# Macaron transformer block with ternary gated feed-forward passes and causal grouped-query attention

A Trainium2 kernel in Tile, and a series of changes to it. Each change is traced through the code, then its result is given.

The kernel keeps all of x in the `NSB` SBUF tiles `xs` and runs on each a ternary-weight gated FFN, causal grouped-query attention, and the same FFN again. The FFN weights are loaded as F32 into the three `raw` tiles, turned into ternary F16 tiles `tu`, `tg` and `td`, and the `raw` tiles are then reused as the query buffers `QS`. The list `f` holds the FFN steps with the weight preparation inserted by position, and five further chains hold normalisation, loads, softmax peaks, exponents and weighted sums, and projections. `run` takes steps only from the front of each chain, by the `issued` names and lags, so the order in which it calls them is the program order. Tile adds the semaphores and hands out the slots: eight PSUM banks under "ps" and one to four slots for each SBUF tag.

## The inputs

The reference program's inputs, by name, type and shape:

~~~text
L0_attn_x: float32 [16, 256, 256]
L0_attn_Wq: float32 [16, 256, 16]
L0_attn_bq: float32 [16, 16]
L0_attn_Wk: float32 [4, 256, 16]
L0_attn_bk: float32 [4, 16]
L0_attn_Wv: float32 [4, 256, 16]
L0_attn_bv: float32 [4, 16]
L0_ffn_W_up: float32 [1024, 256]
L0_ffn_W_gate: float32 [1024, 256]
L0_ffn_W_down: float32 [256, 1024]
~~~

## The kernel

This version passes the check below.

~~~python
from contextlib import ExitStack
import concourse.bass as bass
import concourse.tile as tile
from concourse import mybir
from concourse.masks import make_identity
from concourse._compat import with_exitstack
F32 = mybir.dt.float32
F16 = mybir.dt.float16
BF16 = mybir.dt.bfloat16
I32 = mybir.dt.int32
AF = mybir.ActivationFunctionType
ALU = mybir.AluOpType
AX = mybir.AxisListType
PSUM = bass.MemoryType.PSUM
DRAM = bass.MemoryType.DRAM
P = 128
LN_EPS = 1e-5
TERNARY_EPS = 1e-8
MASK = 61440.0
QTOP = 2.0**12
MROW = 2.0**15
WTOP = 2.0**14
ENG_U = "vvvv"
ENG_G = "vapa"
ENG_D = "aaaa"
NUF = "000000"
NWF = "404000"
AHEAD = 6
SILU = 4
LAG_NORM = 7.0
DOWN_AT = 3
DOWN_GAP = 2
LAG_DOWN = 3.0
NACT = 2
NCUT = 4
PINF = 0
NW4 = 0
PRE = 0
USUM = 1
GSUM = 0
PING = 0
HPU = 0
GFIRST = 0
PINF1 = 0
TDA = 1
PINK = 1
KM = 2
KV = 12
PINA = 0
PINM = 1
PINT = 0
NWARM = 12
NWARM2 = 0
NWARM3 = 0
GCUT = 0
NACT0 = 2
EARLY_F = 3
EARLY_A = 2
LAG_LOAD0 = 12.0
LAG_ROWS0 = 5.0
HP_PARTS = 1000
HP_CAUSAL = 0
HP_NORM = 0
HP_FFN = 0
C1 = 1
C2 = 4
C3 = 5
TD = 6
DR = 6
DS = 2
PM = 9
LAG_NORM0 = 10.0
DOWN_AT0 = 5
DOWN_GAP0 = 1
GU = 1
QKV_LEAD = 11
LAG_ANORM = 6.0
LAG_LOAD = 12.0
GAP_PEAK = 1.0
PEAKS = 2
LAG_PARTS = 1.5
LAG_ROWS = 4.0
G1 = 1
G2 = 1
G3 = 1
GAP_EXP = 1.0
LAG_MAX = 5.0
LAG_PROB = 3.0
PACE = 1.2
PACE_START = 10.0
NORM = 1024.0
@with_exitstack
def macaron_kernel(
    ctx: ExitStack,
    tc: tile.TileContext,
    x: bass.AP,
    w_upT: bass.AP,
    w_gateT: bass.AP,
    w_downT: bass.AP,
    w_qkv: bass.AP,
    b_qkv: bass.AP,
    out: bass.AP,
):
    nc = tc.nc
    B, S, E = x.shape
    F = w_upT.shape[1]
    G, D = 4, 16
    H = E // D
    EC, FC = E // P, F // P
    TT = 512 // P
    NSB = B * S // 512
    NP = 4
    KP = NP * D
    KR = KP + 32
    U = S // 4
    PLAIN, EVEN, ODD = range(3)
    scale = 1.0 / D**0.5
    assert S == 2 * P and H * D == E
    x_t = x.rearrange("(n s) (t p) e -> n p (s t) e", s=2, t=2)
    out_t = out.rearrange("(n s) (t p) e -> n p (s t) e", s=2, t=2)
    const = ctx.enter_context(tc.tile_pool(name="const", bufs=1))
    small = ctx.enter_context(tc.tile_pool(name="small", bufs=4))
    psum = ctx.enter_context(tc.tile_pool(name="psum", bufs=8, space=PSUM))
    def bank(shape, name, dtype=F32):
        t = psum.tile([P, 2048 // mybir.dt.size(dtype)], dtype, tag="ps", name=name)
        n = 1
        for d in shape[1:]:
            n *= d
        v = t[: shape[0], :n]
        if len(shape) == 3:
            v = v.rearrange("p (a b) -> p a b", a=shape[1])
        elif len(shape) == 4:
            v = v.rearrange("p (a b c) -> p a b c", a=shape[1], b=shape[2])
        return v
    xs = [const.tile([P, TT, E], F32, tag=f"x{n}", name=f"x{n}") for n in range(NSB)]
    tu = const.tile([P, EC, F], F16, tag="tu", name="tu")
    tg = const.tile([P, EC, F], F16, tag="tg", name="tg")
    td = const.tile([P, FC, E], F16, tag="td", name="td")
    bqkv = const.tile([P, 3], F32, tag="bqkv", name="bqkv")
    wparts = const.tile([P, 2, EC, 3 * P], F16, tag="wparts", name="wparts")
    unscale = const.tile([P, 3], F32, tag="unscale", name="unscale")
    exp_scale = const.tile([P, 1], F32, tag="exp_scale", name="exp_scale")
    fp = ctx.enter_context(tc.tile_pool(name="fp", bufs=3))
    ap_ = ctx.enter_context(tc.tile_pool(name="ap", bufs=2))
    NBUF = 3
    NVAL = 3
    raw = [const.tile([P, H * S // 2], F32, tag=f"Qs{i}", name=f"Qs{i}") for i in range(NBUF)]
    wu = raw[0].rearrange("p (c f) -> p c f", c=EC)
    wg = raw[1].rearrange("p (c f) -> p c f", c=EC)
    wd = raw[2].rearrange("p (c e) -> p c e", c=FC)
    QS = [r.bitcast(F16).rearrange("p (t h q) -> p t h q", t=2, h=H) for r in raw]
    wqkv = ap_.tile([P, 3, 512], F32, tag="pT", name="wqkv", bufs=4)[:, :EC, : 3 * P]
    def load_x(n):
        nc.sync.dma_start(xs[n], x_t[n])
    load_x(0)
    for w, w_t in ((wu, w_upT), (wg, w_gateT)):
        for i in range(NCUT if w is wu or GCUT else 1):
            nn = NCUT if w is wu or GCUT else 1
            cut = slice(i * F // nn, (i + 1) * F // nn)
            nc.sync.dma_start(w[:, :, cut], w_t.rearrange("(c p) f -> p c f", p=P)[:, :, cut])
    load_x(1)
    nc.sync.dma_start(wd, w_downT.rearrange("(c p) e -> p c e", p=P))
    def load_rest():
        nc.sync.dma_start(wqkv, w_qkv.rearrange("(c p) f -> p c f", p=P))
        nc.sync.dma_start(bqkv, b_qkv)
        for n in range(2, NSB):
            load_x(n)
    ident = const.tile([P, P], F32, tag="ident", name="ident")
    make_identity(nc, ident)
    identh = const.tile([P, P], F16, tag="identh", name="identh")
    nc.vector.tensor_copy(identh, ident)
    ones = const.tile([P, P], F32, tag="ones", name="ones")
    nc.vector.memset(ones, 1.0)
    neg_half = const.tile([P, TT], F32, tag="neg_half", name="neg_half")
    nc.vector.memset(neg_half, -0.5)
    def warm(n, name):
        if n:
            pw = bank([P, P], f"warm_{name}")
            for _ in range(n):
                nc.tensor.matmul(pw, ones, ones, start=True, stop=True)
    warm(NWARM, "start")
    def pin(yes, ins):
        if yes:
            tc.keep_in_program_order(ins)
    box = {}
    lnp = ctx.enter_context(tc.tile_pool(name="lnp", bufs=2))
    hp = ctx.enter_context(tc.tile_pool(name="hp", bufs=2))
    dram = ctx.enter_context(tc.tile_pool(name="dram", bufs=2, space=DRAM))
    Ks = [const.tile([KR + 3, G, 3, S], F16, tag=f"ks{i}", name=f"ks{i}") for i in range(NBUF)]
    VT = [const.tile([P, TT, G, 32], F32, tag=f"vt{i}", name=f"vt{i}") for i in range(NVAL)]
    def constant_rows():
        c = ap_.tile([P, 2, 1536], F16, tag="pT", name="constant_rows", bufs=4)
        k, v = c[:, 0, : 3 * S], c[:, 1, :P]
        nc.gpsimd.memset(k[KP:KR], 0.0)
        ku = k[KP:KR].rearrange("p (v u k) -> p v u k", v=3, k=U)
        for which, base in ((EVEN, 0), (ODD, 32)):
            nc.gpsimd.affine_select(
                out=ku[:, which], in_=ku[:, which], pattern=[[0, S // U], [-1, U]],
                compare_op=ALU.is_ge, fill=-MASK, base=base, channel_multiplier=1,
            )
        nc.gpsimd.memset(k[KR : KR + 3], -MROW)
        nc.gpsimd.memset(v[KP:KR], 0.0)
        vj = v[KP:KR].rearrange("p (j b) -> p j b", b=4)
        nc.gpsimd.affine_select(
            out=vj, in_=vj, pattern=[[1, 32], [0, 4]], compare_op=ALU.not_equal,
            fill=MASK, base=0, channel_multiplier=-1,
        )
        for to in Ks:
            nc.sync.dma_start(
                to[KP : KR + 3].rearrange("p g v k -> p g (v k)"),
                k[KP : KR + 3].unsqueeze(1).to_broadcast([KR + 3 - KP, G, 3 * S]),
            )
        box["queries"] = v
    def constant_values():
        for v in VT:
            nc.gpsimd.memset(v, 0.0)
            nc.gpsimd.memset(v[:, :, :, D : D + 1], 1.0)
    def constant_queries():
        for to in QS:
            nc.sync.dma_start(
                to[KP:KR].rearrange("p t h q -> p (t h) q"),
                box["queries"][KP:KR].unsqueeze(1).to_broadcast([32, 2 * H, P]),
            )
    def ternary_sums(w, name):
        if name == "d":
            cuts = [(w[:, : FC // 2], 1), (w[:, FC // 2 :], 1)]
        elif name == "u" or GCUT:
            fq = F // NCUT
            cuts = [(w[:, :, i * fq : (i + 1) * fq], 0 if i % 2 == 0 and not USUM else 1) for i in range(NCUT - 1)]
            h = fq // 2
            cuts += [(w[:, :, (NCUT - 1) * fq : (NCUT - 1) * fq + h], 0), (w[:, :, (NCUT - 1) * fq + h :], 1)]
        else:
            cuts = [(w[:, : EC // 2], GSUM), (w[:, EC // 2 :], 1)]
        part = small.tile([P, len(cuts)], F32, tag="part", name=f"part_{name}")
        for i, (piece, on_scalar) in enumerate(cuts):
            if on_scalar:
                junk = fp.tile([P] + list(piece.shape[1:]), F16, tag="th", name=f"junk_{name}_{i}")
                nc.scalar.activation(junk, piece, AF.Abs, accum_out=part[:, i : i + 1])
            else:
                pin(PING and name == "g", nc.vector.tensor_reduce(
                    part[:, i : i + 1], piece, AX.XY, ALU.add, apply_absolute_value=True
                ))
        return part
    def ternary_scale(w, name, part):
        n = w.shape[1] * w.shape[2]
        allsum = bank([P, part.shape[1]], f"allsum_{name}")
        nc.tensor.matmul(allsum, ones, part, start=True, stop=True)
        tot = small.tile([P, 1], F32, tag="tot", name=f"tot_{name}")
        nc.vector.tensor_reduce(tot, allsum, AX.X, ALU.add)
        s = const.tile([P, 1], F32, tag=f"s_{name}", name=f"s_{name}")
        nc.vector.tensor_scalar(s, tot, 1.0 / (P * n), TERNARY_EPS, ALU.mult, ALU.add)
        hi = small.tile([P, 1], F32, tag="hi", name=f"hi_{name}")
        nc.vector.tensor_scalar(hi, s, 0.5, None, ALU.mult)
        lo = small.tile([P, 1], F32, tag="lo", name=f"lo_{name}")
        nc.vector.tensor_scalar(lo, s, -0.5, None, ALU.mult)
        return s, hi, lo
    def ternary_piece(wi, ti, hi, lo, name):
        engine = {"u": ENG_U, "g": ENG_G, "d": ENG_D}[name[0]][int(name[1])]
        dn = fp.tile([P] + list(wi.shape[1:]), BF16, tag="th", name=f"dn_{name}")
        if engine == "a":
            nc.scalar.activation(dn, wi, AF.Relu, bias=lo, scale=-1.0)
            nc.scalar.activation(dn, dn, AF.Sign)
        else:
            by = nc.gpsimd if engine == "p" else nc.vector
            pin(PINT and engine == "v", by.tensor_scalar(dn, wi, lo, None, ALU.is_lt))
        nc.vector.scalar_tensor_tensor(ti, wi, hi, dn, ALU.is_gt, ALU.subtract)
    def norm_stages(n, name, factor, finish, early=False):
        xn = lnp.tile([P, TT, E], F32, tag="xn", name=f"xn_{name}", bufs=1)
        mv = small.tile([P, TT, nc.vector.BN_AGGR_DIM], F32, tag="mv", name=f"mv_{name}")
        rstd = small.tile([P, TT], F32, tag="rstd", name=f"rstd_{name}")
        def stats():
            st = small.tile([P, TT, nc.vector.BN_STATS_DIM], F32, tag="st", name=f"st_{name}")
            for t in range(TT):
                pin(PINA if name[0] == "a" else PINF1 if name in ("f0_1", "f0_2") else PINF if name[:2] == "f0" else 0, nc.vector.bn_stats(st[:, t, :], xs[n][:, t, :]))
            for t in range(TT):
                nc.vector.bn_aggr(mv[:, t, :], st[:, t, :])
            ve = small.tile([P, TT], F32, tag="ve", name=f"ve_{name}")
            nc.vector.tensor_scalar(
                ve, mv[:, :, 1], LN_EPS, 1.0 / (factor * factor), ALU.add, ALU.mult
            )
            nc.gpsimd.tensor_tensor(rstd, ve, neg_half, ALU.pow)
        def normalize():
            on_scalar = 2 if name in ("first", "second") else NACT0 if early else NACT
            shift = small.tile([P, TT], F32, tag="shift", name=f"shift_{name}")
            nc.vector.scalar_tensor_tensor(shift, mv[:, :, 0], -1.0, rstd, ALU.mult, ALU.mult)
            for t in range(TT):
                if t < on_scalar:
                    nc.scalar.activation(
                        xn[:, t, :], xs[n][:, t, :], AF.Identity,
                        bias=shift[:, t : t + 1], scale=rstd[:, t : t + 1],
                    )
                else:
                    nc.vector.tensor_scalar(
                        xn[:, t, :], xs[n][:, t, :], mv[:, t, 0:1], rstd[:, t : t + 1],
                        ALU.subtract, ALU.mult,
                    )
        return [stats, normalize] + [lambda f=f: f(xn) for f in finish]
    def ffn_norm(n, name, tag="xT", early=False):
        parts = lnp.tile([P, 2, EC, TT, P], F16, tag="xparts", name=f"xparts_{name}")
        xT = lnp.tile([P, 2 * EC * TT, P], F16, tag=tag, name=f"xT_{name}", bufs=2 if tag == "xT" else 1)
        def high(xn):
            nc.scalar.copy(parts[:, 0].rearrange("p c t e -> p t c e"), xn.rearrange("p t (c e) -> p t c e", c=EC))
        def low(xn):
            nc.gpsimd.tensor_tensor(
                parts[:, 1].rearrange("p c t e -> p t c e"),
                xn.rearrange("p t (c e) -> p t c e", c=EC),
                parts[:, 0].rearrange("p c t e -> p t c e"), ALU.subtract,
            )
            nc.sync.dma_start(xT, parts.rearrange("p a c t e -> p (a c t e)"), transpose=True)
        view = xT.rearrange("p (a c t) q -> p a c (t q)", a=2, c=EC)
        return view, norm_stages(n, name, NORM, [high, low], early)
    def early_norm(n, name):
        xT = lnp.tile([P, 2 * EC * TT, P], F16, tag="xT", name=f"xT_{name}")
        view = xT.rearrange("p (a c t) q -> p a c (t q)", a=2, c=EC)
        def transposed(xn):
            for c in range(EC):
                pt = bank([P, TT, P], f"xt_{name}_{c}")
                for t in range(TT):
                    nc.tensor.transpose(pt[:, t, :], xn[:, t, c * P : (c + 1) * P], ident)
                p2 = pt.rearrange("p t q -> p (t q)")
                nc.scalar.copy(view[:, 0, c, :], p2)
                nc.vector.tensor_tensor(view[:, 1, c, :], p2, view[:, 0, c, :], ALU.subtract)
        return view, norm_stages(n, name, NORM, [transposed])
    waiting = []
    def later(k, fn):
        waiting.append([k, fn])
    def urgent(yes, fn):
        if not yes:
            return fn
        def wrapped(*args):
            with tc.high_priority(yes):
                fn(*args)
        return wrapped
    def tick():
        nonlocal waiting
        due = []
        keep = []
        for w in waiting:
            w[0] -= 1
            (due if w[0] <= 0 else keep).append(w)
        waiting = keep
        for w in due:
            w[1]()
    def stagger(stages, gaps=None):
        at = 0
        for i, s in enumerate(stages):
            if i == 0:
                s()
            else:
                at += gaps[i - 1] if gaps else 1
                later(at, s)
    scales = {}
    ffn_ready = {}
    def ffn_prepare(key):
        n, p = key
        if key == order[1]:
            view, stages = early_norm(n, "second")
        else:
            view, stages = ffn_norm(n, f"f{p}_{n}", early=p == 0 and n < EARLY_F)
        ffn_ready[key] = view
        return stages
    hidden = {}
    half_done = {}
    def products(key, f, w, acc):
        for c in range(EC):
            for a in range(2):
                nc.tensor.matmul(
                    acc, w[:, c, f * P : (f + 1) * P], ffn_ready[key][:, a, c, :],
                    start=(c == 0 and a == 0), stop=(c == EC - 1 and a == 1),
                )
    def ffn_up(key, f):
        name = f"{key[1]}_{key[0]}_{f}"
        if key == order[0] and f < 6:
            warm(int(NUF[f]), f"u{f}")
        up = bank([P, 512], f"u_{name}")
        products(key, f, tu, up)
        half_done[key, f] = up
    def ffn_unit(key, f):
        n, p = key
        name = f"{p}_{n}_{f}"
        if f == 0:
            hidden[key] = hp.tile([P, FC, 2, 512], F16, tag="hT", name=f"hT_{p}_{n}")
        hT = hidden[key]
        if (key, f) not in half_done:
            ffn_up(key, f)
        up = half_done.pop((key, f))
        gate = bank([P, 512], f"g_{name}")
        if key == order[0] and f < 6:
            warm(int(NWF[f]), f"g{f}")
        products(key, f, tg, gate)
        th = fp.tile([P, 512], F32, tag="th", name=f"th_{name}")
        h = fp.tile([P, 512], F32, tag="h", name=f"h_{name}")
        if key in order[:SILU]:
            nc.scalar.activation(th, up, AF.Silu, scale=scales["one_u"])
            nc.vector.scalar_tensor_tensor(h, gate, scales["per_u"], th, ALU.mult, ALU.mult)
        else:
            nc.scalar.activation(th, up, AF.Tanh, scale=scales["half_u"])
            nc.vector.scalar_tensor_tensor(th, th, 1.0, up, ALU.add, ALU.mult)
            nc.vector.scalar_tensor_tensor(
                h, gate, 0.25 / (NORM * NORM), th, ALU.mult, ALU.mult
            )
        def split():
            nc.scalar.copy(hT[:, f, 0, :], h)
            nc.gpsimd.tensor_tensor(hT[:, f, 1, :], h, hT[:, f, 0, :], ALU.subtract)
        later(1, urgent(HP_FFN, split))
    def ffn_down(key, t):
        n, p = key
        hT = hidden[key]
        acc = bank([P, E], f"d_{p}_{n}_{t}")
        for f in range(FC):
            for a in range(2):
                nc.tensor.matmul(
                    acc, hT[:, f, a, t * P : (t + 1) * P], td[:, f, :],
                    start=(f == 0 and a == 0), stop=(f == FC - 1 and a == 1),
                )
        xt = xs[n][:, t, :]
        nc.vector.scalar_tensor_tensor(xt, acc, scales["out"], xt, ALU.mult, ALU.add)
        if p == 1:
            nc.sync.dma_start(out_t[n][:, t, :], xt)
    made = {}
    def attention_prepare(n):
        view, stages = ffn_norm(n, f"a_{n}", "xTa", n < EARLY_A)
        made[n] = {"xT": view}
        return stages
    def project(n, j):
        xT = made[n]["xT"]
        ps = bank([P, 512], f"qkv_{n}_{j}")
        terms = [(a, b, c) for a, b in ((0, 0), (0, 1), (1, 0)) for c in range(EC)]
        for i, (a, b, c) in enumerate(terms):
            nc.tensor.matmul(
                ps, wparts[:, a, c, j * P : (j + 1) * P], xT[:, b, c, :],
                start=(i == 0), stop=(i == len(terms) - 1),
            )
        rows = P if j < 2 else G * D
        full = ap_.tile([P, 512], F32, tag="full", name=f"full_{n}_{j}")
        sp = ap_.tile([P, 2, 512], F16, tag="sp", name=f"sp_{n}_{j}")
        if j < 2:
            to = full.rearrange("p (t j b) -> p t j b", t=TT, b=4)
            src = ps.rearrange("p (t b j) -> p t j b", t=TT, b=4)
        else:
            to, src = full, ps
        nc.scalar.activation(
            to, src, AF.Identity, bias=bqkv[:, j : j + 1], scale=unscale[:, j : j + 1]
        )
        if j == 2:
            made[n]["full"] = full
            dr = dram.tile([KP, G, 512], F16, tag="kd", name=f"kd_{n}")
            made[n]["kd"] = dr
        else:
            dr = dram.tile([KP, H // 2, 512], F16, tag=f"qd{j}", name=f"qd{j}_{n}")
            made[n][f"qd{j}"] = dr
        high = sp[:, 0].rearrange("p (t j b) -> p t j b", t=TT, b=4) if j < 2 else sp[:, 0]
        nc.vector.tensor_scalar(
            high[:rows], src[:rows], unscale[:rows, j : j + 1], bqkv[:rows, j : j + 1], ALU.mult, ALU.add
        )
        def last():
            nc.gpsimd.tensor_tensor(sp[:rows, 1, :], full[:rows], sp[:rows, 0, :], ALU.subtract)
            v = dr.rearrange("(r d) h t -> (d h) r t", r=NP)
            src = sp[:rows]
            if j < 2:
                nc.sync.dma_start(v[:, 0:2], src)
                nc.sync.dma_start(v[:, 2:4], src)
            else:
                for r in range(2):
                    nc.sync.dma_start(
                        v[:, 2 * r : 2 * r + 2], src[:, r : r + 1, :].to_broadcast([rows, 2, 512])
                    )
        later(1, last)
    def values(n):
        vT = made[n]["full"]
        pv = bank([P, TT, G, D], f"v_{n}")
        for t in range(TT):
            nc.tensor.transpose(
                pv[:, t].rearrange("p g d -> p (g d)"),
                vT[G * D :, t * P : (t + 1) * P], ident[G * D :, G * D :],
            )
        nc.vector.tensor_copy(VT[n % NVAL][:, :, :, 0:D], pv)
    def load(q):
        n, s = divmod(q, 2)
        Qs, k = QS[q % NBUF], Ks[q % NBUF][0:KP]
        made[n][s] = Qs
        for j in range(2):
            for t in range(2):
                nc.sync.dma_start(
                    Qs[0:KP, t, j * H // 2 : (j + 1) * H // 2, :],
                    made[n][f"qd{j}"][:, :, s * S + t * P : s * S + (t + 1) * P],
                )
        src = made[n]["kd"][:, :, s * S : (s + 1) * S]
        for which in range(3):
            nc.sync.dma_start(k[:, :, which, :], src)
    peaks = {}
    def peak(q, u):
        n, s = divmod(q, 2)
        Qs = made[n][s].rearrange("p t h (j b) -> p t (h j) b", b=4)
        if u == 0:
            peaks[q] = small.tile([P, 10, 8], F32, tag="tops", name=f"tops_{q}", bufs=2)
        sc = bank([P, 8, U], f"s_{q}_{u}")
        k = Ks[q % NBUF][0:KR]
        def scores(at, g, b):
            c, odd = divmod(b, 2)
            for which, first, n in ((PLAIN, 0, c), (ODD if odd else EVEN, c, 1)):
                if n:
                    nc.tensor.matmul(
                        sc[:, at : at + n, :], Qs[0:KR, b // 4, g * P : (g + 1) * P, b % 4],
                        k[:, g, which, first * U : (first + n) * U], start=True, stop=True,
                    )
                at += n
        if u < 8:
            g, odd = divmod(u, 2)
            scores(0, g, 6 + odd)
            scores(4, g, 4 + odd)
            scores(7, g, odd)
        else:
            for i in range(4):
                scores(2 * i, 2 * (u - 8) + i // 2, 2 + i % 2)
        nc.vector.tensor_reduce(peaks[q][:, u, :], sc, AX.X, ALU.max)
    def peak_parts(q):
        tops = peaks.pop(q)
        pm = bank([P, 2, G * 8], f"peak_{q}")
        pk = pm[:, 0].rearrange("p (t g b) -> p t g b", t=2, g=G)
        each = tops[:, 0:8, :].rearrange("p (g e) k -> p g e k", g=G)
        pairs = tops[:, 8:10, :].rearrange("p a (g e k) -> p (a g) e k", g=2, e=2)
        nc.vector.tensor_reduce(pk[:, 1, :, 2:4], each[:, :, :, 0:4], AX.X, ALU.max)
        nc.vector.tensor_reduce(pk[:, 1, :, 0:2], each[:, :, :, 4:7], AX.X, ALU.max)
        nc.vector.tensor_reduce(pk[:, 0, :, 2:4], pairs, AX.X, ALU.max)
        nc.vector.tensor_reduce(pk[:, 0, :, 0:2], each[:, :, :, 7:8], AX.X, ALU.max)
        r = pm[:, 1]
        parts4 = small.tile([P, 3, 2 * G, 4], F16, tag="pparts", name=f"pparts_{q}")
        parts = parts4.rearrange("p a c b -> p a (c b)")
        p2 = pm[:, 0]
        nc.vector.tensor_scalar(parts[:, 0], p2, 1.0 / MROW, None, ALU.mult)
        nc.vector.scalar_tensor_tensor(r, p2, 1.0 / MROW, parts[:, 0], ALU.mult, ALU.subtract)
        nc.vector.tensor_copy(parts[:, 1], r)
        nc.vector.tensor_tensor(parts[:, 2], r, parts[:, 1], ALU.subtract)
        peaks[q] = parts4
    def peak_rows(q):
        n, s = divmod(q, 2)
        parts = peaks.pop(q)
        pt = bank([6 * G, 4, P], f"pt_{q}", F16)
        for b in range(4):
            nc.tensor.transpose(pt[:, b, :], parts[:, :, :, b].rearrange("p a c -> p (a c)"), identh)
        rows = small.tile([6 * G, 4 * P], F16, tag="prows", name=f"prows_{q}", bufs=1)
        nc.scalar.copy(rows.rearrange("c (p b) -> c p b", b=4), pt.rearrange("c b p -> c p b"))
        nc.scalar.dma_start(
            made[n][s][KR : KR + 3].rearrange("a t (g h) q -> a (t g) (h q)", g=G), rows
        )
    probs = {}
    def exponents(q, g):
        n, s = divmod(q, 2)
        Qs, ks = made[n][s], Ks[q % NBUF]
        pT = ap_.tile([P, 3, 512], F32, tag="pT", name=f"pT_{q}_{g}", bufs=4)
        probs[q, g] = pT
        every = slice(0, KR + 3)
        for u in range(3):
            sc = bank([P, 512], f"st_{q}_{g}_{u}")
            if u < 2:
                keys, mov = ks[every, g, PLAIN, 0:P], Qs[every, u, 4 * g : 4 * g + 4, :]
            else:
                keys, mov = ks[every, g, PLAIN, P:], Qs[every, 1, 4 * g : 4 * g + 4, :]
            nc.tensor.matmul(sc, keys, mov, start=True, stop=True)
            nc.scalar.activation(
                pT[:, u, :].rearrange("p (h b j) -> p h b j", h=4, b=4),
                sc.rearrange("p (h j b) -> p h b j", h=4, b=4), AF.Exp, scale=exp_scale,
            )
        def causal():
            for u in (0, 2):
                v = pT[:, u, :].rearrange("p (h t) -> p h t", h=4)
                nc.gpsimd.affine_select(
                    out=v, in_=v, pattern=[[0, 4], [1, P]], compare_op=ALU.is_ge,
                    fill=0.0, base=0, channel_multiplier=-1,
                )
        later(1, urgent(HP_CAUSAL, causal))
    sums = {}
    def weighted(q):
        n, s = divmod(q, 2)
        v = VT[n % NVAL]
        pT = [probs.pop((q, g)) for g in range(G)]
        o = [bank([P, 2, S], f"o_{q}_{gp}") for gp in range(2)]
        first = True
        for i2 in range(2):
            for half in range(2):
                for gp in range(2):
                    g = 2 * gp + i2
                    for i in range(4):
                        cut = slice(i * P, (i + 1) * P)
                        moving = pT[g][:, 0:2, cut] if half == 0 else pT[g][:, 2, cut]
                        pin(not first, nc.tensor.matmul(
                            o[gp][32 * i : 32 * i + 32, i2, half * P :], v[:, 2 * s + half, g, :], moving,
                            start=half == 0, stop=half == 1, tile_position=(0, 32 * i),
                        ))
                        first = False
        for gp in range(2):
            oT = ap_.tile([P, 2, S], F32, tag="oT", name=f"oT_{q}_{gp}", bufs=2)
            nc.scalar.copy(oT, o[gp])
            sums[q, gp] = oT
    def attended(q, gp):
        n, s = divmod(q, 2)
        ot = bank([P, 2, 2 * P], f"ot_{q}_{gp}").rearrange("p b (h d) -> p b h d", d=32)
        oT = sums.pop((q, gp))
        for gg in range(2):
            for b in range(2):
                nc.tensor.transpose(
                    ot[:, b, 4 * gg : 4 * gg + 4, :].rearrange("p h d -> p (h d)"),
                    oT[:, gg, b * P : (b + 1) * P], ident,
                )
        rs = small.tile([P, 2, 8, 1], F32, tag="rs", name=f"rs_{q}_{gp}")
        nc.vector.reciprocal(rs, ot[:, :, :, D : D + 1])
        att = ap_.tile([P, 2, 8, D], F32, tag="att", name=f"att_{q}_{gp}")
        nc.vector.tensor_tensor(att, ot[:, :, :, 0:D], rs.to_broadcast([P, 2, 8, D]), ALU.mult)
        xt = xs[n][:, 2 * s : 2 * s + 2, gp * P : (gp + 1) * P]
        def residual():
            nc.gpsimd.tensor_tensor(xt, xt, att.rearrange("p b h d -> p b (h d)"), ALU.add)
        later(1, residual)
    issued = {}
    clock = 0.0
    class Step:
        def __init__(self, cost, fn, name=None, after=()):
            self.cost, self.fn, self.name, self.after = cost, fn, name, after
        def possible(self):
            return all(e in issued for e, _ in self.after)
        def early(self):
            return max([issued[e] + lag - clock for e, lag in self.after], default=0.0)
    def issue(step):
        nonlocal clock
        step.fn()
        clock += step.cost
        if step.name is not None:
            issued[step.name] = clock
        tick()
    order = [(n, 0) for n in range(AHEAD)]
    for n in range(NSB):
        order.append((n, 1))
        if n + AHEAD < NSB:
            order.append((n + AHEAD, 0))
    def ffn_chain():
        steps = []
        for i, key in enumerate(order):
            mine = [
                Step(1.73, lambda key=key, f=f: ffn_unit(key, f), ("unit", key, f),
                     [(("norm", key), LAG_NORM)] if f == 0 else [])
                for f in range(FC)
            ]
            steps += mine
        for i, key in enumerate(order):
            n, p = key
            at = 8 * (i + 1) + 4 * i
            for t in range(TT):
                down_at, down_gap = (DOWN_AT, DOWN_GAP) if i else (DOWN_AT0, DOWN_GAP0)
                steps.insert(
                    min(at + (down_at + down_gap * t if i + 1 < len(order) else t), len(steps)),
                    Step(1.75, lambda t=t, k=key: ffn_down(k, t), ("down", n, p, t),
                         [(("unit", key, FC - 1), LAG_DOWN)]),
                )
        return steps
    def prepares():
        steps = []
        for i, key in enumerate(order[1:]):
            n, p = key
            def go(key=key, i=i):
                if i == 0:
                    with tc.high_priority():
                        for stage in ffn_prepare(key):
                            stage()
                    issued["norm", key] = clock
                    return
                stages = [urgent(HP_NORM, x) for x in ffn_prepare(key)]
                stagger(stages + [lambda: issued.setdefault(("norm", key), clock)], [G1, G2, G3, 1])
            need = [(("unit", order[i], 1 if i else GU), 0.0)]
            if p == 1:
                need.append((("attended", 2 * n + 1, 1), 0.5))
            steps.append(Step(0.0, go, None, need))
        return steps
    def qkv_chain():
        steps = []
        for n in range(NSB):
            def norm(n=n):
                stages = attention_prepare(n)
                stagger(stages + [lambda: issued.setdefault(("anorm", n), clock)], [G1, G2, G3, 1])
            need = [(("down", n, 0, TT - 1), 1.0)]
            if n > 1:
                need.append((("load", 2 * n - 3), 0.0))
            if n >= NVAL:
                need.append((("weighted", 2 * (n - NVAL) + 1), 0.0))
            at = 8 * n - QKV_LEAD
            if at >= 0:
                need.append((("exponents", at // 4, at % 4), 0.0))
            steps.append(Step(0.0, norm, None, need))
            for j in (2, 0, 1):
                steps.append(Step(
                    1.3, lambda j=j, n=n: project(n, j), ("project", n, j), [(("anorm", n), LAG_NORM if n else LAG_NORM0)]
                ))
            steps.append(Step(0.2, lambda n=n: values(n), ("values", n), [(("project", n, 2), 2.0)]))
        return steps
    def load_chain():
        steps = []
        for q in range(2 * NSB):
            need = [(("project", q // 2, 1), 3.0)]
            if q >= NBUF:
                need.append((("exponents", q - NBUF, 3), 0.0))
            steps.append(Step(0.0, lambda q=q: load(q), ("load", q), need))
        return steps
    def peak_chain():
        steps = []
        for q in range(2 * NSB):
            for u in range(0, 10, PEAKS):
                need = [(("peak", q, u - PEAKS), GAP_PEAK)] if u else [(("load", q), LAG_LOAD if q else LAG_LOAD0)]
                if q >= 2 and u == 0:
                    need.append((("exponents", q - 2, 3), 0.0))
                def some(q=q, u=u):
                    for i in range(PEAKS):
                        peak(q, u + i)
                steps.append(Step(0.23 * PEAKS, some, ("peak", q, u), need))
            steps.append(Step(
                0.0, lambda q=q: urgent(HP_PARTS, peak_parts)(q), ("parts", q), [(("peak", q, 10 - PEAKS), LAG_PARTS)]
            ))
            steps.append(Step(0.22, lambda q=q: peak_rows(q), ("rows", q), [(("parts", q), LAG_ROWS if q else LAG_ROWS0)]))
        return steps
    def sequence_chain():
        steps = []
        for q in range(2 * NSB):
            e = [
                Step(0.66, lambda q=q, g=g: exponents(q, g), ("exponents", q, g),
                     [(("exponents", q, g - 1), GAP_EXP)] if g else
                     [(("rows", q), LAG_MAX), (("values", q // 2), 0.0)])
                for g in range(4)
            ]
            w = Step(2.9, lambda q=q: weighted(q), ("weighted", q), [(("exponents", q, 3), LAG_PROB)])
            a = [
                Step(0.43, lambda q=q, h=h: attended(q, h), ("attended", q, h), [(("weighted", q), 1.2 + 0.4 * h)])
                for h in range(2)
            ]
            steps.append(e + [w] + a)
        flat = []
        for q, mine in enumerate(steps):
            flat += mine
        for q in range(1, 2 * NSB):
            i = 7 * q
            flat[i - 2 : i + 1] = [flat[i], flat[i - 2], flat[i - 1]]
        return flat
    def run(f, chains):
        tf = sum(s.cost for s in f) - 40.0
        ta = sum(s.cost for c in chains for s in c)
        df = da = 0.0
        while f or any(chains):
            ready = [c for c in chains if c and c[0].possible()]
            due = [c for c in ready if c[0].early() <= 0.0]
            if due and da / ta <= (df - PACE_START) / tf * PACE:
                da += due[0][0].cost
                issue(due[0].pop(0))
            elif f and f[0].possible() and f[0].early() <= 0.0:
                df += f[0].cost
                issue(f.pop(0))
            else:
                if f and f[0].possible():
                    ready.append(f)
                if due:
                    best = due[0]
                elif ready:
                    best = min(ready, key=lambda c: c[0].early())
                else:
                    assert waiting, "no step can be issued"
                    tick()
                    continue
                if best is f:
                    df += best[0].cost
                else:
                    da += best[0].cost
                issue(best.pop(0))
    view, stages = early_norm(0, "first")
    ffn_ready[order[0]] = view
    issued["norm", order[0]] = -99.0
    with tc.high_priority():
        stages[0]()
        stages[1]()
    with (tc.high_priority() if HPU else ExitStack()):
        su, hi_u, lo_u = ternary_scale(wu, "u", ternary_sums(wu, "u"))
        ternary_piece(wu[:, :, : 2 * P], tu[:, :, : 2 * P], hi_u, lo_u, "u0")
    half_u = const.tile([P, 1], F32, tag="half_u", name="half_u")
    nc.vector.tensor_scalar(half_u, su, 0.5 / NORM, None, ALU.mult)
    scales["half_u"] = half_u
    one_u = const.tile([P, 1], F32, tag="one_u", name="one_u")
    nc.vector.tensor_scalar(one_u, su, 1.0 / NORM, None, ALU.mult)
    scales["one_u"] = one_u
    per_u = const.tile([P, 1], F32, tag="per_u", name="per_u")
    nc.vector.tensor_scalar(per_u, su, 2.0 * NORM, None, ALU.mult)
    nc.vector.reciprocal(per_u, per_u)
    scales["per_u"] = per_u
    if GFIRST:
        part_g = ternary_sums(wg, "g")
    warm(NWARM2, "first")
    stages[2]()
    warm(NWARM3, "second")
    if not GFIRST:
        part_g = ternary_sums(wg, "g")
    for i in range(PRE):
        ffn_up(order[0], i)
    warm(NW4, "third")
    sg, hi_g, lo_g = ternary_scale(wg, "g", part_g)
    def ternary_columns(i):
        cut = slice(i * 2 * P, (i + 1) * 2 * P)
        if i:
            ternary_piece(wu[:, :, cut], tu[:, :, cut], hi_u, lo_u, f"u{i}")
        ternary_piece(wg[:, :, cut], tg[:, :, cut], hi_g, lo_g, f"g{i}")
    def ternary_down_sums():
        box["part_d"] = ternary_sums(wd, "d")
    def ternary_down():
        sd, hi_d, lo_d = ternary_scale(wd, "d", box["part_d"])
        scales["cut_d"] = hi_d, lo_d
        so = const.tile([P, 1], F32, tag="so", name="so")
        nc.vector.tensor_tensor(so, su, sg, ALU.mult)
        nc.vector.tensor_tensor(so, so, sd, ALU.mult)
        scales["out"] = so
    def ternary_rows(i):
        cut = slice(2 * i, 2 * i + 2)
        ternary_piece(wd[:, cut], td[:, cut], *scales["cut_d"], f"d{i}")
    columns = ((0, E), (E, E + G * D), (E + G * D, E + 2 * G * D))
    def projections_most():
        most = small.tile([P, 5], F32, tag="most", name="most")
        nc.gpsimd.memset(most[:, 4:5], 0.0)
        for i, (lo, hi) in enumerate(columns):
            ins = nc.vector.tensor_reduce(
                most[:, i : i + 1], wqkv[:, :, lo:hi], AX.XY, ALU.max, apply_absolute_value=True
            )
            pin(PINM, ins)
        pin(PINM, nc.vector.tensor_reduce(
            most[:, 3:4], bqkv[:, 0:2], AX.X, ALU.max, apply_absolute_value=True
        ))
        pin(PINM, nc.vector.tensor_reduce(
            most[: G * D, 4:5], bqkv[: G * D, 2:3], AX.X, ALU.max, apply_absolute_value=True
        ))
        box["most"] = most
    def projections_top():
        mt = bank([5, P], "mt")
        nc.tensor.transpose(mt, box["most"], ident)
        top = small.tile([5, 1], F32, tag="top", name="top")
        nc.vector.tensor_reduce(top, mt, AX.X, ALU.max)
        diag = small.tile([5, 5], F32, tag="diag", name="diag")
        nc.vector.tensor_scalar(diag, ident[0:5, 0:5], top, None, ALU.mult)
        box["diag"] = diag
    def projections_split():
        every = bank([P, 5], "every")
        nc.tensor.matmul(every, ones[0:5, :], box["diag"], start=True, stop=True)
        power = small.tile([P, 5], F32, tag="power", name="power")
        nc.vector.tensor_scalar(power[:, 0:3], every[:, 0:3], 2.0**-100, None, ALU.max)
        nc.vector.tensor_copy(power[:, 3:5], every[:, 3:5])
        nc.vector.scalar_tensor_tensor(
            power[:, 3:5], power[:, 0:2], float(E), power[:, 3:5], ALU.mult, ALU.add
        )
        nc.vector.tensor_scalar(power[:, 3:5], power[:, 3:5], 2.0**-40, None, ALU.max)
        bits = small.tile([P, 5], I32, tag="bits", name="bits")
        nc.gpsimd.memset(bits, 0x7F800000)
        nc.vector.tensor_tensor(power.bitcast(I32), power.bitcast(I32), bits, ALU.bitwise_and)
        up = small.tile([P, 5], F32, tag="up", name="up")
        nc.vector.reciprocal(up, power)
        nc.vector.tensor_scalar(up[:, 0:3], up[:, 0:3], WTOP, None, ALU.mult)
        nc.vector.tensor_scalar(up[:, 3:5], up[:, 3:5], QTOP, None, ALU.mult)
        for i, (lo, hi) in enumerate(columns):
            w = wqkv[:, :, lo:hi]
            nc.scalar.activation(w, w, AF.Identity, scale=up[:, i : i + 1])
        nc.vector.tensor_copy(wparts[:, 0], wqkv)
        nc.gpsimd.tensor_tensor(wparts[:, 1], wqkv, wparts[:, 0], ALU.subtract)
        down = 1.0 / (WTOP * NORM)
        keys, values = slice(0, G * D), slice(G * D, 2 * G * D)
        for j in range(2):
            nc.vector.scalar_tensor_tensor(
                unscale[:, j : j + 1], power[:, 0:1], down, up[:, 3:4], ALU.mult, ALU.mult
            )
        nc.vector.scalar_tensor_tensor(
            unscale[keys, 2:3], power[keys, 1:2], down, up[keys, 4:5], ALU.mult, ALU.mult
        )
        nc.vector.tensor_scalar(unscale[values, 2:3], power[values, 2:3], down, None, ALU.mult)
        nc.vector.tensor_scalar(bqkv[:, 0:2], bqkv[:, 0:2], up[:, 3:4], None, ALU.mult)
        nc.vector.tensor_scalar(bqkv[keys, 2:3], bqkv[keys, 2:3], up[keys, 4:5], None, ALU.mult)
        nc.vector.scalar_tensor_tensor(
            exp_scale, power[:, 3:4], scale / (QTOP * QTOP), power[:, 4:5], ALU.mult, ALU.mult
        )
    ternary_columns(0)
    load_rest()
    f = ffn_chain()
    for at, fn in (
        (16, constant_queries), (PM + 11, projections_split), (KM, constant_rows), (KV, constant_values), (PM + 7, projections_top), (PM, projections_most),
        (DR + 3 * DS, lambda: ternary_rows(3)), (DR + 2 * DS, lambda: ternary_rows(2)),
        (DR + DS, lambda: ternary_rows(1)), (DR, lambda: ternary_rows(0)), (TD, ternary_down), (TDA, ternary_down_sums),
        (C3, lambda: ternary_columns(3)), (C2, lambda: ternary_columns(2)), (C1, lambda: ternary_columns(1)),
    ):
        f.insert(at, Step(0.0, fn))
    run(f, [prepares(), load_chain(), sequence_chain(), peak_chain(), qkv_chain()])
    while waiting:
        tick()
def kernel(
    L0_attn_x, L0_attn_Wq, L0_attn_bq, L0_attn_Wk, L0_attn_bk, L0_attn_Wv, L0_attn_bv,
    L0_ffn_W_up, L0_ffn_W_gate, L0_ffn_W_down,
):
    import numpy as np
    import concourse.bacc as bacc
    from concourse.bass_utils import run_bass_kernel_spmd
    x, wq, bq, wk, bk, wv, bv, w_up, w_gate, w_down = (
        np.asarray(a)
        for a in (
            L0_attn_x, L0_attn_Wq, L0_attn_bq, L0_attn_Wk, L0_attn_bk, L0_attn_Wv, L0_attn_bv,
            L0_ffn_W_up, L0_ffn_W_gate, L0_ffn_W_down,
        )
    )
    H, E, D = wq.shape
    G = wk.shape[0]
    q = wq.reshape(2, H // 2, E, D).transpose(2, 0, 3, 1)
    k = wk.transpose(1, 2, 0)
    v = wv.transpose(1, 0, 2)
    w_qkv = np.concatenate([q.reshape(E, -1), k.reshape(E, -1), v.reshape(E, -1)], axis=1)
    b_q = bq.reshape(2, H // 2, D).transpose(0, 2, 1)
    b_qkv = np.concatenate([b_q.reshape(-1), bk.T.reshape(-1), bv.reshape(-1)]).reshape(3, -1).T
    given = {
        "x": x, "w_upT": w_up.T, "w_gateT": w_gate.T, "w_downT": w_down.T,
        "w_qkv": w_qkv, "b_qkv": b_qkv,
    }
    nc = bacc.Bacc("TRN2", target_bir_lowering=False, num_devices=1)
    arrays, args = {}, []
    for name, a in given.items():
        a = np.ascontiguousarray(a)
        arrays[f"in_{name}"] = a
        args.append(
            nc.dram_tensor(f"in_{name}", a.shape, mybir.dt.from_np(a.dtype), kind="ExternalInput").ap()
        )
    args.append(nc.dram_tensor("out_0", x.shape, F32, kind="ExternalOutput").ap())
    with tile.TileContext(nc, schedule_with_timeline_sim=True) as tc:
        macaron_kernel(tc, *args)
    r = run_bass_kernel_spmd(nc, [arrays], core_ids=[0])
    return r.results[0]["out_0"]
~~~

## The check

Each version is built for the chip and then run in the instruction-level simulator with its race detector on. The run must end, and the outputs must be finite and agree with the reference within bounds. A version can fail by a data race (a PSUM bank conflict among them), a semaphore race, a deadlock, NaN or inf, wrong values, a read of memory that it has not written, or a refusal by the build. The simulator fills memory that was never written with NaN and refuses most reads of bytes that still belong to an earlier tile. Tile gives a tile its slot at its first write; tiles of one tag take their slots in the order in which the code first writes them, while other ready work may be reordered; a deadlock over slots is found when the kernel is built.

## Change 1, to the kernel above

~~~diff
--- before.py
+++ after.py
@@ -149,7 +149,7 @@
     wg = raw[1].rearrange("p (c f) -> p c f", c=EC)
     wd = raw[2].rearrange("p (c e) -> p c e", c=FC)
     QS = [r.bitcast(F16).rearrange("p (t h q) -> p t h q", t=2, h=H) for r in raw]
-    wqkv = ap_.tile([P, 3, 512], F32, tag="pT", name="wqkv", bufs=4)[:, :EC, : 3 * P]
+    wqkv = ap_.tile([P, 3, 512], F32, tag="pT", name="wqkv", bufs=3)[:, :EC, : 3 * P]
     def load_x(n):
         nc.sync.dma_start(xs[n], x_t[n])
     load_x(0)
@@ -189,7 +189,7 @@
     Ks = [const.tile([KR + 3, G, 3, S], F16, tag=f"ks{i}", name=f"ks{i}") for i in range(NBUF)]
     VT = [const.tile([P, TT, G, 32], F32, tag=f"vt{i}", name=f"vt{i}") for i in range(NVAL)]
     def constant_rows():
-        c = ap_.tile([P, 2, 1536], F16, tag="pT", name="constant_rows", bufs=4)
+        c = ap_.tile([P, 2, 1536], F16, tag="pT", name="constant_rows", bufs=3)
         k, v = c[:, 0, : 3 * S], c[:, 1, :P]
         nc.gpsimd.memset(k[KP:KR], 0.0)
         ku = k[KP:KR].rearrange("p (v u k) -> p v u k", v=3, k=U)
@@ -395,9 +395,10 @@
             nc.vector.scalar_tensor_tensor(h, gate, scales["per_u"], th, ALU.mult, ALU.mult)
         else:
             nc.scalar.activation(th, up, AF.Tanh, scale=scales["half_u"])
-            nc.vector.scalar_tensor_tensor(th, th, 1.0, up, ALU.add, ALU.mult)
+            tmp = fp.tile([P, 512], F32, tag="tmp", name=f"tmp_{name}")
+            nc.vector.scalar_tensor_tensor(tmp, th, 1.0, up, ALU.add, ALU.mult)
             nc.vector.scalar_tensor_tensor(
-                h, gate, 0.25 / (NORM * NORM), th, ALU.mult, ALU.mult
+                h, gate, 0.25 / (NORM * NORM), tmp, ALU.mult, ALU.mult
             )
         def split():
             nc.scalar.copy(hT[:, f, 0, :], h)
@@ -548,7 +549,7 @@
     def exponents(q, g):
         n, s = divmod(q, 2)
         Qs, ks = made[n][s], Ks[q % NBUF]
-        pT = ap_.tile([P, 3, 512], F32, tag="pT", name=f"pT_{q}_{g}", bufs=4)
+        pT = ap_.tile([P, 3, 512], F32, tag="pT", name=f"pT_{q}_{g}", bufs=3)
         probs[q, g] = pT
         every = slice(0, KR + 3)
         for u in range(3):
@@ -571,37 +572,36 @@
                 )
         later(1, urgent(HP_CAUSAL, causal))
     sums = {}
-    def weighted(q):
+    def weighted(q, gp):
         n, s = divmod(q, 2)
         v = VT[n % NVAL]
-        pT = [probs.pop((q, g)) for g in range(G)]
-        o = [bank([P, 2, S], f"o_{q}_{gp}") for gp in range(2)]
+        groups = (2 * gp, 2 * gp + 1)
+        pT = [probs.pop((q, g)) for g in groups]
+        o = [bank([P, S], f"o_{q}_{g}") for g in groups]
         first = True
-        for i2 in range(2):
-            for half in range(2):
-                for gp in range(2):
-                    g = 2 * gp + i2
-                    for i in range(4):
-                        cut = slice(i * P, (i + 1) * P)
-                        moving = pT[g][:, 0:2, cut] if half == 0 else pT[g][:, 2, cut]
-                        pin(not first, nc.tensor.matmul(
-                            o[gp][32 * i : 32 * i + 32, i2, half * P :], v[:, 2 * s + half, g, :], moving,
-                            start=half == 0, stop=half == 1, tile_position=(0, 32 * i),
-                        ))
-                        first = False
-        for gp in range(2):
-            oT = ap_.tile([P, 2, S], F32, tag="oT", name=f"oT_{q}_{gp}", bufs=2)
-            nc.scalar.copy(oT, o[gp])
-            sums[q, gp] = oT
+        for half in range(2):
+            for i2, g in enumerate(groups):
+                for i in range(4):
+                    at = o[i2][32 * i : 32 * i + 32]
+                    moving = pT[i2][:, 2 * half : 2, i * P : (i + 1) * P] if half == 0 else pT[i2][:, 2, i * P : (i + 1) * P]
+                    pin(not first, nc.tensor.matmul(
+                        at[:, half * P :], v[:, 2 * s + half, g, :], moving,
+                        start=half == 0, stop=half == 1, tile_position=(0, 32 * i),
+                    ))
+                    first = False
+        for i2, g in enumerate(groups):
+            oT = ap_.tile([P, S], F32, tag="oT", name=f"oT_{q}_{g}", bufs=3)
+            nc.scalar.copy(oT, o[i2])
+            sums[q, g] = oT
     def attended(q, gp):
         n, s = divmod(q, 2)
         ot = bank([P, 2, 2 * P], f"ot_{q}_{gp}").rearrange("p b (h d) -> p b h d", d=32)
-        oT = sums.pop((q, gp))
         for gg in range(2):
+            oT = sums.pop((q, 2 * gp + gg))
             for b in range(2):
                 nc.tensor.transpose(
                     ot[:, b, 4 * gg : 4 * gg + 4, :].rearrange("p h d -> p (h d)"),
-                    oT[:, gg, b * P : (b + 1) * P], ident,
+                    oT[:, b * P : (b + 1) * P], ident,
                 )
         rs = small.tile([P, 2, 8, 1], F32, tag="rs", name=f"rs_{q}_{gp}")
         nc.vector.reciprocal(rs, ot[:, :, :, D : D + 1])
@@ -680,7 +680,7 @@
             if n > 1:
                 need.append((("load", 2 * n - 3), 0.0))
             if n >= NVAL:
-                need.append((("weighted", 2 * (n - NVAL) + 1), 0.0))
+                need.append((("weighted", 2 * (n - NVAL) + 1, 1), 0.0))
             at = 8 * n - QKV_LEAD
             if at >= 0:
                 need.append((("exponents", at // 4, at % 4), 0.0))
@@ -724,17 +724,22 @@
                      [(("rows", q), LAG_MAX), (("values", q // 2), 0.0)])
                 for g in range(4)
             ]
-            w = Step(2.9, lambda q=q: weighted(q), ("weighted", q), [(("exponents", q, 3), LAG_PROB)])
+            w = [
+                Step(1.64, lambda q=q, gp=gp: weighted(q, gp), ("weighted", q, gp),
+                     [(("exponents", q, 2 * gp + 1), LAG_PROB)])
+                for gp in range(2)
+            ]
             a = [
-                Step(0.43, lambda q=q, h=h: attended(q, h), ("attended", q, h), [(("weighted", q), 1.2 + 0.4 * h)])
+                Step(0.43, lambda q=q, h=h: attended(q, h), ("attended", q, h),
+                     [(("weighted", q, h), 1.2)])
                 for h in range(2)
             ]
-            steps.append(e + [w] + a)
+            steps.append([e[0], e[1], e[2], w[0], e[3], a[0], w[1], a[1]])
         flat = []
         for q, mine in enumerate(steps):
             flat += mine
         for q in range(1, 2 * NSB):
-            i = 7 * q
+            i = 8 * q
             flat[i - 2 : i + 1] = [flat[i], flat[i - 2], flat[i - 1]]
         return flat
     def run(f, chains):
~~~

The change splits weighted per gp with single-group o and oT tiles, interleaves its steps with exponents and attended, cuts tag "pT" to three slots, and gives the Tanh branch a tmp tile. Two things are to be checked: whether each pT slot's last reader is issued before the write that needs the slot, and whether each o bank's matmuls accumulate both halves over exactly the intended columns.

One q contributes `[e[0], e[1], e[2], w[0], e[3], a[0], w[1], a[1]]`, and the rotation at `i = 8 * q` puts the next q's e[0] just before w[1]. Three exponents fill three slots. The matmuls of w[0] are the last readers of groups 0 and 1, so e[3] and the next e[0] take slots whose readers are already issued. w[1] then frees groups 2 and 3 for the next e[1] and e[2]. The two oT tiles of w[0] are read by a[0], which stands before w[1], so three oT slots suffice. `wqkv` and `constant_rows` are last read in projections_split and constant_queries, both issued before the first project, hence before any exponents.

Each o bank now holds one group. For half 0 the moving operand is planes 0:2, 256 columns written from column 0 with start set; for half 1 it is plane 2, 128 columns written from `half * P` = 128 without start. The four i use partitions 0, 32, 64 and 96. By the Trainium skill's page "PSUM — Partial Sum Buffer", a start clears bits only in its bank and quadrants, and each bank and quadrant gets one start. Columns 128 to 255 therefore add, and 0 to 127 keep the first half.

Verdict: it passes the check.

Result: the version passed the check.

## Change 2, on top of change 1

~~~diff
--- before.py
+++ after.py
@@ -256,7 +256,7 @@
         return s, hi, lo
     def ternary_piece(wi, ti, hi, lo, name):
         engine = {"u": ENG_U, "g": ENG_G, "d": ENG_D}[name[0]][int(name[1])]
-        dn = fp.tile([P] + list(wi.shape[1:]), BF16, tag="th", name=f"dn_{name}")
+        dn = fp.tile([P] + list(wi.shape[1:]), BF16, tag="tmp", name=f"dn_{name}")
         if engine == "a":
             nc.scalar.activation(dn, wi, AF.Relu, bias=lo, scale=-1.0)
             nc.scalar.activation(dn, dn, AF.Sign)
@@ -883,7 +883,7 @@
     load_rest()
     f = ffn_chain()
     for at, fn in (
-        (16, constant_queries), (PM + 11, projections_split), (KM, constant_rows), (KV, constant_values), (PM + 7, projections_top), (PM, projections_most),
+        (16, constant_queries), (PM + 4, projections_split), (KM, constant_rows), (KV, constant_values), (PM + 2, projections_top), (PM, projections_most),
         (DR + 3 * DS, lambda: ternary_rows(3)), (DR + 2 * DS, lambda: ternary_rows(2)),
         (DR + DS, lambda: ternary_rows(1)), (DR, lambda: ternary_rows(0)), (TD, ternary_down), (TDA, ternary_down_sums),
         (C3, lambda: ternary_columns(3)), (C2, lambda: ternary_columns(2)), (C1, lambda: ternary_columns(1)),
~~~

The change moves ternary_piece's dn from tag "th" to tag "tmp" and inserts projections_top and projections_split earlier in the step list. Two things are to be checked: whether projections_most, projections_top and projections_split still run in that order after all inserts and before project reads wparts, and whether dn and the Tanh branch's tmp can share three slots with every earlier holder released.

The inserts run one at a time, so each shifts what stands behind it. projections_split goes in at 13, then constant_rows at 2 and constant_values at 12 move it to 15; projections_top at 11 and projections_most at 9 follow. The list then has projections_most at 9, projections_top at 12, projections_split at 17 and the first `ffn_down` at 18. The ternary inserts only add steps before or between these. `f.pop(0)` keeps the order, and the first attention norm needs `("down", 0, 0, 3)`, so project follows projections_split.

Both tiles come from `fp` with its three default slots; dn is 1024 bytes per partition and tmp 2048, and a slot takes the larger. There are twelve dn tiles, each last read by the `scalar_tensor_tensor` that ends its own `ternary_piece`. The Tanh branch starts with the fifth key of `order`, after 32 units, while the last dn belongs to `ternary_rows(3)` among the units of the second key. Each tmp is read by the very next vector line. Every earlier holder's reader is issued first and waits for no later tile of the tag.

Verdict: it passes the check.

Result: the version passed the check.

## Change 3, on top of change 2

~~~diff
--- before.py
+++ after.py
@@ -883,7 +883,7 @@
     load_rest()
     f = ffn_chain()
     for at, fn in (
-        (16, constant_queries), (PM + 4, projections_split), (KM, constant_rows), (KV, constant_values), (PM + 2, projections_top), (PM, projections_most),
+        (16, constant_queries), (PM + 11, projections_split), (KM, constant_rows), (KV, constant_values), (PM + 7, projections_top), (PM, projections_most),
         (DR + 3 * DS, lambda: ternary_rows(3)), (DR + 2 * DS, lambda: ternary_rows(2)),
         (DR + DS, lambda: ternary_rows(1)), (DR, lambda: ternary_rows(0)), (TD, ternary_down), (TDA, ternary_down_sums),
         (C3, lambda: ternary_columns(3)), (C2, lambda: ternary_columns(2)), (C1, lambda: ternary_columns(1)),
~~~

The change returns projections_split and projections_top to insert positions PM + 11 and PM + 7, leaving dn in tag "tmp". Two things are to be checked: whether projections_split is issued before the first project reads wparts, unscale and bqkv, and whether wqkv's "pT" slot is released by its last reader before an exponents tile needs it among three slots.

Before the ternary inserts the list has projections_most at 9, projections_top at 17, the fourth `ffn_down` of the first key at 21, two units at 22 and 23, and projections_split at 24. The first attention norm waits for that `ffn_down`, and project(0, 2) is due only `LAG_NORM0` = 10.0 after "anorm" is recorded. Until then the other chains offer only steps of cost 0.0, so the clock moves through `f` alone. The two units cost 3.46 and carry no condition, so projections_split, at cost 0.0, is issued well inside the 10.0 and fills wparts, unscale and bqkv.

The tag "pT" is first written by `wqkv`, then `constant_rows`, then pT_0_0, which fills the third slot. pT_0_1 and pT_0_2 need the slots of `wqkv` and `constant_rows`. The last reads of `wqkv` are the two writes of wparts in projections_split. exponents(0, 0) follows rows, parts, peak, load(0) and project(0, 1), so those reads are issued first. The slot of `constant_rows` ends with constant_queries, which stands ahead of the fourth `ffn_down`. Neither reader waits for a pT tile.

Verdict: it passes the check.

Result: the version passed the check.

## Change 4, on top of change 1

~~~diff
--- before.py
+++ after.py
@@ -395,10 +395,9 @@
             nc.vector.scalar_tensor_tensor(h, gate, scales["per_u"], th, ALU.mult, ALU.mult)
         else:
             nc.scalar.activation(th, up, AF.Tanh, scale=scales["half_u"])
-            tmp = fp.tile([P, 512], F32, tag="tmp", name=f"tmp_{name}")
-            nc.vector.scalar_tensor_tensor(tmp, th, 1.0, up, ALU.add, ALU.mult)
+            nc.vector.scalar_tensor_tensor(th, th, 1.0, up, ALU.add, ALU.mult)
             nc.vector.scalar_tensor_tensor(
-                h, gate, 0.25 / (NORM * NORM), tmp, ALU.mult, ALU.mult
+                h, gate, 0.25 / (NORM * NORM), th, ALU.mult, ALU.mult
             )
         def split():
             nc.scalar.copy(hT[:, f, 0, :], h)
@@ -883,7 +882,7 @@
     load_rest()
     f = ffn_chain()
     for at, fn in (
-        (16, constant_queries), (PM + 11, projections_split), (KM, constant_rows), (KV, constant_values), (PM + 7, projections_top), (PM, projections_most),
+        (16, constant_queries), (PM + 4, projections_split), (KM, constant_rows), (KV, constant_values), (PM + 2, projections_top), (PM, projections_most),
         (DR + 3 * DS, lambda: ternary_rows(3)), (DR + 2 * DS, lambda: ternary_rows(2)),
         (DR + DS, lambda: ternary_rows(1)), (DR, lambda: ternary_rows(0)), (TD, ternary_down), (TDA, ternary_down_sums),
         (C3, lambda: ternary_columns(3)), (C2, lambda: ternary_columns(2)), (C1, lambda: ternary_columns(1)),
~~~

The change drops the tmp tile, so the Tanh branch updates th in place, and inserts projections_top and projections_split earlier. Two things are to be checked: whether the in-place scalar_tensor_tensor on th reads each element before overwriting it and feeds h the same product, and whether the mt and every banks can take "ps" slots at their new places with box["most"] and box["diag"] already set.

`nc.vector.scalar_tensor_tensor(th, th, 1.0, up, ALU.add, ALU.mult)` names the same 512 F32 elements of th as input and output, and element i of the result uses only th[i] and up[i]. The Trainium skill's page "VectorE: DVE Perf Modes" describes elements streaming through eight stages, and a hazard where a single-source op with both read ports partially overlaps its output. Here the ranges coincide, there are two tensor inputs, and up lies in PSUM, so that mode is excluded. Each element is read before its result is written. h then reads th, which holds (tanh + 1) times up, the value tmp held.

After all inserts the list has projections_most at 16, projections_top at 21, projections_split at 26 and the first `ffn_down` at 27. box["most"] is thus set before projections_top, and box["diag"] before projections_split. The banks `mt` and `every` are each read only inside their own step. The up and gate banks of the surrounding units are likewise read inside theirs, so eight "ps" slots have no holder that waits for a later step.

Verdict: it passes the check.

Result: the version passed the check.

## Change 5, on top of change 1

~~~diff
--- before.py
+++ after.py
@@ -113,6 +113,7 @@
     KP = NP * D
     KR = KP + 32
     U = S // 4
+    DS = D + 2
     PLAIN, EVEN, ODD = range(3)
     scale = 1.0 / D**0.5
     assert S == 2 * P and H * D == E
@@ -256,7 +257,7 @@
         return s, hi, lo
     def ternary_piece(wi, ti, hi, lo, name):
         engine = {"u": ENG_U, "g": ENG_G, "d": ENG_D}[name[0]][int(name[1])]
-        dn = fp.tile([P] + list(wi.shape[1:]), BF16, tag="th", name=f"dn_{name}")
+        dn = fp.tile([P] + list(wi.shape[1:]), BF16, tag="tmp", name=f"dn_{name}")
         if engine == "a":
             nc.scalar.activation(dn, wi, AF.Relu, bias=lo, scale=-1.0)
             nc.scalar.activation(dn, dn, AF.Sign)
@@ -599,9 +600,10 @@
         for gg in range(2):
             oT = sums.pop((q, 2 * gp + gg))
             for b in range(2):
-                nc.tensor.transpose(
-                    ot[:, b, 4 * gg : 4 * gg + 4, :].rearrange("p h d -> p (h d)"),
-                    oT[:, b * P : (b + 1) * P], ident,
+                nc.tensor.matmul(
+                    ot[:, b, 4 * gg : 4 * gg + 4, 0:DS], oT[:, b * P : (b + 1) * P],
+                    ident.rearrange("p (h d) -> p h d", d=32)[:, :, 0:DS],
+                    start=True, stop=True, is_transpose=True,
                 )
         rs = small.tile([P, 2, 8, 1], F32, tag="rs", name=f"rs_{q}_{gp}")
         nc.vector.reciprocal(rs, ot[:, :, :, D : D + 1])
~~~

The change defines DS = D + 2 inside macaron_kernel, moves dn to tag "tmp", and has attended transpose only DS columns per head through matmul with is_transpose. Two things are to be checked: whether the sliced identity makes matmul write every ot column that reciprocal and tensor_tensor read, and whether every ternary_rows step reads wd before constant_queries overwrites it and fills td before ffn_down.

The matmul writes `ot[:, b, 4 * gg : 4 * gg + 4, 0:DS]`, columns 0 to 17 of each head, and the identity slice picks the same 18 of every 32 columns. By the Trainium skill's page "TensorE: Matmul & The Clock Gate" a transpose is in.T @ identity. reciprocal reads column 16 and tensor_tensor columns 0 to 15, so each column they read is among the 18 that the output names.

`DS = D + 2` makes DS a local of `macaron_kernel`, so the insert positions also read 18 where the module's 2 stood. `ternary_rows` goes in at 60, 42, 24 and 6 for i = 3, 2, 1 and 0. When these inserts start, the first key's `ffn_down` steps stand at 16, 18, 19 and 21. Only `ternary_rows(0)`, at 6, precedes them, and it fills `td[:, 0:2]`. The first `ffn_down` multiplies by `td[:, f, :]` for f = 0 to 7, and at f = 2 it reads rows of td that no earlier step wrote.

constant_queries, at 20, also overwrites partitions 64 to 95 of the tile behind wd before rows 1 to 3 are made. The first `ffn_down` comes before it, so the unwritten td is met first.

Verdict: it reads memory that it has not written, or goes out of bounds.

Result: the version read memory that it had not written, or went out of bounds.

~~~text
RuntimeError: Attempt to read data for sbuf tensor td_74 (id: 16) accessed memory that's uninitialized
~~~
